# A change to a kernel

A Trainium2 kernel in raw Bass. Each change is traced through the code before it is run; then its result is given, and at the end why.

## The inputs

The reference program's inputs, by name, type and shape:

~~~text
dense_ctx: float32 [512, 16]
ids: int32 [512, 32]
tbl_0: float32 [1000, 16]
tbl_1: float32 [1250, 16]
tbl_2: float32 [1000, 16]
tbl_3: float32 [125000, 16]
tbl_4: float32 [1000, 16]
tbl_5: float32 [1000, 16]
tbl_6: float32 [125000, 16]
tbl_7: float32 [12500, 16]
tbl_8: float32 [1250, 16]
tbl_9: float32 [1000, 16]
tbl_10: float32 [12500, 16]
tbl_11: float32 [125000, 16]
tbl_12: float32 [1000, 16]
tbl_13: float32 [12500, 16]
tbl_14: float32 [12500, 16]
tbl_15: float32 [12500, 16]
tbl_16: float32 [12500, 16]
tbl_17: float32 [1250, 16]
tbl_18: float32 [1000, 16]
tbl_19: float32 [1250, 16]
tbl_20: float32 [1000, 16]
tbl_21: float32 [1250, 16]
tbl_22: float32 [125000, 16]
tbl_23: float32 [1000, 16]
tbl_24: float32 [1000, 16]
tbl_25: float32 [1000, 16]
tbl_26: float32 [1250, 16]
tbl_27: float32 [12500, 16]
tbl_28: float32 [12500, 16]
tbl_29: float32 [12500, 16]
tbl_30: float32 [1250, 16]
tbl_31: float32 [125000, 16]
W_top1: float32 [272, 512]
b_top1: float32 [512]
W_top2: float32 [512, 256]
b_top2: float32 [256]
W_top3: float32 [256, 1]
L0_rec_W0: float32 [128, 1024]
L0_rec_b0: float32 [128]
L0_rec_W1: float32 [128, 2048]
L0_rec_b1: float32 [128]
L0_rec_W2: float32 [128, 2048]
L0_rec_b2: float32 [128]
~~~

## The kernel

This version passes the check below. Lines that stand in the diff are not repeated here, as marked.

~~~python
# ... lines 1 to 4 stand in the diff
FIELDS, EMBED, BATCH = 32, 16, 512
HALF = 64
ROWS = 32
CHUNKS = BATCH // ROWS
N = ROWS * EMBED
GATHERS = FIELDS * ROWS // P
GROUP = 4
TILES = FIELDS * HALF // P
GROUPS = TILES // GROUP
# ... lines 14 to 21 stand in the diff
F32R = mybir.dt.float32r
I32 = mybir.dt.int32
U32 = mybir.dt.uint32
# ... lines 25 to 53 stand in the diff
    return tiles.rearrange("p t o -> p (t o)")
def dlrm_tower(nc, idx_in, row0_in, ident_in, signs_in, columns_in, table, dense, w_cin, w_top1, w_top2, out):
    with ExitStack() as ctx:
        def sb(name, shape, dt=F32):
            return ctx.enter_context(nc.sbuf_tensor(name, shape, dt))
        def psum(name):
            return ctx.enter_context(nc.psum_tensor(name, [P, N], F32))
        def sem(name):
            return ctx.enter_context(nc.semaphore(name))
        x_dram = nc.dram_tensor("x_scratch", (2, 2 * FIELDS, N), F32, kind="Internal").ap()
        idx = sb("idx", [P, CHUNKS * GATHERS], I32)
        row0 = sb("row0", [P, CHUNKS * GATHERS], I32)
        rows_all = sb("rows_all", [P, CHUNKS * GATHERS], I32)
        rows_now = sb("rows_now", [P, 2, GATHERS], I32)
        ident = sb("ident", [P, P])
        signs = sb("signs", [P, 2])
        gathered = sb("gathered", [P, 2, GATHERS, EMBED])
        x_t = sb("x_t", [P, P])
        x_pair = sb("x_pair", [P, 2, TILES, N])
        x_rep = sb("x_rep", [P, N])
        x_rot = sb("x_rot", [P, GROUP, N])
        x_half = sb("x_half", [P, N])
        z = sb("z", [P, Z_SLOTS, GROUP, N])
        z_high = sb("z_high", [P, PAIR_SLOTS, 2, N], F32R)
        z_low = sb("z_low", [P, PAIR_SLOTS, 2, N], F32R)
        zl_full = sb("zl_full", [P, N])
        zl_high = sb("zl_high", [P, N], F32R)
        zl_parts = sb("zl_parts", [P, N], F32R)
        w_sym = sb("w_sym", [P, GROUP + 1, FIELDS, GROUP])
        w_direct = sb("w_direct", [P, TILES, P])
        w_high = sb("w_high", [P, GROUP + TILES, P], F32R)
        w_low = sb("w_low", [P, GROUP + TILES, P], F32R)
        wl_high = sb("wl_high", [P, P], F32R)
        wl_parts = sb("wl_parts", [P, P], F32R)
        columns = sb("columns", [P, 11])
        bias, bt1, bt2, wt3 = columns[:, 0:3], columns[:, 3:7], columns[:, 7:9], columns[:, 9:11]
        kept01 = sb("kept01", [P, 2, N])
        kept2 = sb("kept2", [P, N])
        sum01 = sb("sum01", [P, BATCH])
        sum2 = sb("sum2", [P, BATCH])
        dense_rows = sb("dense_rows", [P, BATCH // P, EMBED])
        dense_t = sb("dense_t", [EMBED, BATCH])
        wt1 = sb("wt1", [P, 2, 512])
        wt1_dense = sb("wt1_dense", [EMBED, 512])
        wt2 = sb("wt2", [P, 4, 256])
        result = sb("result", [1, BATCH])
        hid1 = x_pair[:, 0, 0:4, :]
        hid2 = x_pair[:, 0, 4:6, :]
        w_raw = [x_pair[:, 1, 4 * i:4 * i + 4, :].rearrange("p t n -> p (t n)") for i in range(4)]
        w0_wide = w_raw[2].rearrange("p (f g) -> p f g", f=FIELDS)
        w0_tall = w_raw[3].rearrange("p (f g) -> p f g", g=FIELDS)
        acc0, acc1, acc2 = psum("acc0"), psum("acc1"), psum("acc2")
        h1 = psum("h1")
        h2 = [psum("h2_even"), psum("h2_odd")]
        x_bank = psum("x_bank")
        spare = psum("spare")
        w_bank = [spare, h2[1]]
        top_bank = [h1, h2[0], x_bank, spare]
        idx_here, w0_here, w1_here, w2_here = sem("idx_here"), sem("w0_here"), sem("w1_here"), sem("w2_here")
        ident_here, small_here, top_here = sem("ident_here"), sem("small_here"), sem("top_here")
        wide_made = sem("wide_made")
        rows_made, rows_copied = sem("rows_made"), sem("rows_copied")
        sym_made, w_turned, w_rounded, w_ready = sem("sym_made"), sem("w_turned"), sem("w_rounded"), sem("w_ready")
        w_copied = sem("w_copied")
        dense_here, dense_turned, dense_ready = sem("dense_here"), sem("dense_turned"), sem("dense_ready")
        gather_done = [sem("gather_even"), sem("gather_odd")]
        x_turned, x_copied, x_stored, x0_here = sem("x_turned"), sem("x_copied"), sem("x_stored"), sem("x0_here")
        xp_here = [[sem(f"xp_here_{b}_{k}") for k in range(GROUPS)] for b in range(2)]
# ... lines 122 to 128 stand in the diff
        top1_done, hid1_ready = sem("top1_done"), sem("hid1_ready")
        top2_done, hid2_ready, top3_done = sem("top2_done"), sem("hid2_ready"), sem("top3_done")
        result_ready, out_stored = sem("result_ready"), sem("out_stored")
        def at(first, per_iteration, turn):
            return first if turn is None else first + turn * (2 * per_iteration)
        def all_iterations(eng, iteration):
            for c in range(FIRST):
                iteration(c, None)
            with eng.Fori(0, TURNS) as turn:
                iteration(FIRST, turn)
                iteration(FIRST + 1, turn)
            for c in range(FIRST + 2 * TURNS, CHUNKS + 1):
                iteration(c, None)
        block = ctx.enter_context(nc.Block())
        @block.sync
        def _(sp):
            sp.dma_start(idx[:], idx_in).then_inc(idx_here, 16)
            sp.dma_start(row0[:], row0_in).then_inc(idx_here, 16)
            w0 = w_cin[0].rearrange("o (f g) -> o f g", g=FIELDS)
            for half in range(2):
                sp.dma_start(w0_tall[:, half * FIELDS:(half + 1) * FIELDS, :], w0).then_inc(w0_here, 16)
            sp.dma_start(w_raw[0], w_cin[1]).then_inc(w1_here, 16)
            sp.dma_start(w_raw[1], w_cin[2]).then_inc(w2_here, 16)
            def store_x(c, turn):
                sp.wait_ge(x_copied, at(c + 1, 1, turn))
                for half in range(2):
                    rows = x_dram[c % 2, half * FIELDS:(half + 1) * FIELDS, :]
                    sp.dma_start(rows.rearrange("(q j) (e b) -> (j e) q b", j=GATHERS, b=ROWS),
                                 x_t[:].rearrange("p (q b) -> p q b", b=ROWS)).then_inc(x_stored, 16)
            def load_x0(c, turn):
                sp.wait_ge(x_stored, at(32 * (c + 1), 32, turn))
                x = x_dram[c % 2]
                wide = [FIELDS, GROUP, N]
                sp.dma_start(x_rep[:], x[0:FIELDS].unsqueeze(1).to_broadcast(wide)).then_inc(x0_here, 16)
                for j in range(GROUP):
                    rotated = bass.AP(x.tensor, x.offset + GROUP * j * N, [[N, FIELDS], [N, GROUP], [1, N]])
                    sp.dma_start(x_rot[:, j, :], rotated).then_inc(x0_here, 16)
                sp.dma_start(x_half[:], x[ROT:ROT + FIELDS].unsqueeze(1).to_broadcast(wide)).then_inc(x0_here, 16)
            def load_pair(c, k):
                src = x_dram[c % 2, 2 * GROUP * k:2 * GROUP * (k + 1), :].rearrange("(t a) n -> a t n", a=2)
                for a in range(2):
                    sp.dma_start(x_pair[HALF * a:HALF * (a + 1), c % 2, GROUP * k:GROUP * (k + 1), :],
                                 src[a:a + 1].to_broadcast([HALF, GROUP, N])).then_inc(xp_here[c % 2][k], 16)
            store_x(0, None)
            load_x0(0, None)
            for k in range(GROUPS):
                load_pair(0, k)
            store_x(1, None)
            load_x0(1, None)
            sp.wait_ge(w_turned, W_LOTS)
# ... lines 179 to 185 stand in the diff
                    if k == 2 and c + 2 < CHUNKS:
                        load_x0(c + 2, turn)
                    if c and c + 1 < CHUNKS:
                        sp.wait_ge(z_made, at(used[k], STEPS, turn))
                        load_pair(c + 1, k)
            all_iterations(sp, iteration)
            sp.wait_ge(result_ready, 1)
            sp.dma_start(out.rearrange("b o -> o b"), result[:]).then_inc(out_stored, 16)
            sp.wait_ge(out_stored, 16)
        @block.gpsimd
        def _(pool):
            def copy_rows(c, turn):
                first = c * GATHERS if turn is None else turn * (2 * GATHERS) + c * GATHERS
                nc.gpsimd.tensor_copy(rows_now[:, c % 2, :],
                                      rows_all[:, bass.ds(first, GATHERS)]).then_inc(rows_copied, 1)
                pool.wait_ge(rows_copied, at(c + 1, 1, turn))
            def gather(c, j):
                pool.indirect_dma_start(
                    gathered[:, c % 2, j, :], None, table,
                    bass.IndirectOffsetOnAxis(ap=rows_now[:, c % 2, j:j + 1].bitcast(U32), axis=0),
                ).then_inc(gather_done[c % 2], 16)
            pool.wait_ge(rows_made, 1)
            for c in range(3):
                if c == 2:
                    pool.wait_ge(x_turned, 1)
                copy_rows(c, None)
# ... lines 212 to 225 stand in the diff
            all_iterations(pool, iteration)
        @block.vector
        def _(dve):
            dve.wait_ge(idx_here, 32)
            nc.vector.tensor_tensor(rows_all[:], idx[:], row0[:], ALU.add).then_inc(rows_made, 1)
            def diagonals(raw, first, dims):
                return bass.AP(raw.tensor, raw.offset + first, [list(raw.ap[0])] + dims)
            wide, tall = 2 * FIELDS, FIELDS
            nc.vector.memset(w_sym[:, GROUP], 0.0).then_inc(sym_made, 1)
            dve.wait_ge(wide_made, 2)
            nc.vector.tensor_tensor(
                w_sym[:, 0:GROUP],
                diagonals(w0_wide, 0, [[GROUP, GROUP], [wide + 1, FIELDS], [1, GROUP]]),
                diagonals(w0_tall, 0, [[GROUP * tall, GROUP], [tall + 1, FIELDS], [tall, GROUP]]),
                ALU.add).then_inc(sym_made, 1)
            dve.wait_ge(sym_made, 2)
            nc.vector.tensor_copy(w_sym[:, 0, :, 0], diagonals(w0_wide, 0, [[wide + 1, FIELDS]])).then_inc(sym_made, 1)
            nc.vector.tensor_tensor(
                w_sym[:, GROUP, 0:ROT, 0:3],
                diagonals(w0_wide, ROT, [[wide + 1, ROT], [0, 3]]),
                diagonals(w0_tall, ROT * tall, [[tall + 1, ROT], [0, 3]]),
                ALU.add).then_inc(sym_made, 1)
            dve.wait_ge(small_here, 16 * SMALL)
            for u in range(W_LOTS):
                dve.wait_ge(w_rounded, u + 1)
                if u == 1:
                    op = nc.vector.scalar_tensor_tensor(out=wl_parts[:], in0=wl_high[:].bitcast(F32),
                                                        scalar=signs[:, 1:2], in1=w_bank[1][:, 0:P],
                                                        op0=ALU.mult, op1=ALU.add)
                else:
                    first, n, column = split_weights(u)
                    op = nc.vector.tensor_tensor(flat(w_low[:, first:first + n]), w_bank[u % 2][:, column:],
                                                 flat(w_high[:, first:first + n]).bitcast(F32), ALU.subtract)
# ... lines 259 to 312 stand in the diff
            nc.vector.tensor_copy(result[:], acc2[0:1, :]).then_inc(result_ready, 1)
        @block.scalar
        def _(act):
            act.dma_start(ident[:], ident_in).then_inc(ident_here, 16)
            smalls = [(signs[:], signs_in), (columns[:], columns_in)]
            assert len(smalls) == SMALL
            for dst, src in smalls:
                act.dma_start(dst, src).then_inc(small_here, 16)
            act.dma_start(dense_rows[:], dense.rearrange("(t p) e -> p t e", p=P)).then_inc(dense_here, 16)
            act.wait_ge(w0_here, 32)
# ... lines 323 to 329 stand in the diff
                else:
                    first, n, column = split_weights(u)
                    if column:
                        nc.scalar.activation(flat(w_direct[:, 2 * (u - 2):2 * (u - 1)]), w_bank[u % 2][:, 0:column],
# ... lines 334 to 355 stand in the diff
            def layer_out(layer, chunk, pairs, turn):
                act.wait_ge(pairs_used, at(pairs, SPLITS, turn))
                if layer == 2:
                    relu(kept2[:], acc2, 2).then_inc(kept2_out, 1)
                    return
                acc, h, ready, out_sem = ((acc0, h1, h1_ready, kept0_out),
                                          (acc1, h2[chunk % 2], h2_ready, kept1_out))[layer]
                relu(h[0:HALF, :], acc, layer, 1)
# ... lines 364 to 392 stand in the diff
            assert len(tops) == TOPS
            for dst, src in tops:
                act.dma_start(dst, src).then_inc(top_here, 16)
            all_iterations(act, iteration)
            act.wait_ge(sum2_made, CHUNKS - 1)
            layer_out(2, CHUNKS - 1, SPLITS * CHUNKS, None)
            act.wait_ge(top_here, 16 * TOPS)
            for m in range(4):
                act.wait_ge(top1_done, m + 1)
                nc.scalar.activation(hid1[:, m, :], top_bank[m][:], ACT.Relu, bias=bt1[:, m:m + 1]).then_inc(hid1_ready, 1)
            for m in range(2):
                act.wait_ge(top2_done, m + 1)
                nc.scalar.activation(hid2[:, m, :], (acc0, acc1)[m][:], ACT.Relu, bias=bt2[:, m:m + 1]).then_inc(hid2_ready, 1)
        @block.tensor
        def _(pe):
            def turn_x(c, turn):
                pe.wait_ge(gather_done[c % 2], at(16 * GATHERS * (c // 2 + 1), 8 * GATHERS, turn))
                if c:
                    pe.wait_ge(x_copied, at(c, 1, turn))
                nc.tensor.transpose(x_bank[:, 0:P], gathered[:, c % 2].rearrange("p j e -> p (j e)"),
# ... lines 413 to 418 stand in the diff
                    pe.wait_ge(w1_here, 16)
                elif u == 6:
                    pe.wait_ge(w2_here, 16)
                if u >= 2:
                    pe.wait_ge(w_ready, u - 1)
                if u < 2:
                    flat_sym = w_sym[:].rearrange("o j f i -> o (j f i)")
                    tiles = [flat_sym[:, t * P:(t + 1) * P] for t in (range(GROUP) if u == 0 else [GROUP])]
                else:
                    layer, k = divmod(u - 2, GROUPS)
                    tiles = [w_raw[layer][:, t * P:(t + 1) * P] for t in range(GROUP * k, GROUP * (k + 1))]
# ... lines 430 to 479 stand in the diff
                pe.wait_ge(sum01_made, CHUNKS)
                pe.wait_ge(x_copied, CHUNKS)
                for m in range(4):
                    cols = slice(m * P, (m + 1) * P)
# ... lines 484 to 492 stand in the diff
                                 start=False, stop=True).then_inc(top1_done, 1)
            for k in range(4):
                pe.wait_ge(hid1_ready, k + 1)
                for m in range(2):
                    op = nc.tensor.matmul((acc0, acc1)[m][:], wt2[:, k, m * P:(m + 1) * P], hid1[:, k, :],
                                          start=k == 0, stop=k == 3)
                    if k == 3:
                        op.then_inc(top2_done, 1)
            for k in range(2):
                pe.wait_ge(hid2_ready, k + 1)
                op = nc.tensor.matmul(acc2[0:1, :], wt3[:, k:k + 1], hid2[:, k, :], start=k == 0, stop=k == 1)
            op.then_inc(top3_done, 1)
def kernel(**inputs):
    import concourse.bacc as bacc
    import numpy as np
    from concourse.bass_utils import run_bass_kernel_spmd
    tables = [np.asarray(inputs[f"tbl_{f}"]) for f in range(FIELDS)]
    first = np.concatenate([[0], np.cumsum([t.shape[0] for t in tables])[:-1]]).astype(np.int32)
    lay = lambda a: np.ascontiguousarray(
        a.reshape(CHUNKS, ROWS, P // ROWS, GATHERS).transpose(2, 1, 0, 3).reshape(P, CHUNKS * GATHERS))
    signs = np.zeros((P, 2), np.float32)
    signs[1::GROUP, 0] = -1.0
    signs[2::GROUP, 1] = -1.0
    arrays = {
        "idx": lay(np.asarray(inputs["ids"])),
        "row0": lay(np.broadcast_to(first, (BATCH, FIELDS))),
        "ident": np.eye(P, dtype=np.float32),
        "signs": signs,
        "table": np.concatenate(tables, axis=0),
        "dense_ctx": np.asarray(inputs["dense_ctx"]),
    }
    for i in range(3):
        arrays[f"W{i}"] = np.asarray(inputs[f"L0_rec_W{i}"])
    for name in ("W_top1", "W_top2"):
        arrays[name] = np.asarray(inputs[name])
    per_row = [inputs[name] for name in ("L0_rec_b0", "L0_rec_b1", "L0_rec_b2", "b_top1", "b_top2", "W_top3")]
    arrays["columns"] = np.concatenate([np.asarray(a).reshape(-1, P) for a in per_row], axis=0).T
    arrays = {f"in_{name}": np.ascontiguousarray(a) for name, a in arrays.items()}
    nc = bacc.Bacc("TRN2", target_bir_lowering=False, num_devices=1)
    ap = {name[3:]: nc.dram_tensor(name, a.shape, mybir.dt.from_np(a.dtype), kind="ExternalInput").ap()
          for name, a in arrays.items()}
    out = nc.dram_tensor("out", (BATCH, 1), F32, kind="ExternalOutput").ap()
    dlrm_tower(nc, ap["idx"], ap["row0"], ap["ident"], ap["signs"], ap["columns"], ap["table"], ap["dense_ctx"],
               [ap[f"W{i}"] for i in range(3)], ap["W_top1"], ap["W_top2"], out)
    return run_bass_kernel_spmd(nc, [arrays], core_ids=[0]).results[0]["out"]
~~~

## The check

Each version is built for the chip and then run in the instruction-level simulator with its race detector on. The run must end, and the outputs must be finite and agree with the reference within bounds. A version can fail by a data race, a semaphore race, a deadlock, NaN or inf, wrong values, a read of memory that it has not written, or a refusal by the build. The simulator fills memory that was never written with NaN and refuses most reads of bytes that still belong to an earlier tile.

## Change 1, to the kernel above

~~~diff
--- before.py
+++ after.py
@@ -1,4 +1,5 @@
 from contextlib import ExitStack
+from dataclasses import dataclass
 import concourse.bass as bass
 from concourse import mybir
 P = 128
@@ -14,8 +15,12 @@
 ROT = FIELDS // 2
 Z_SLOTS, PAIR_SLOTS = 3, 5
 W_LOTS = 2 + 2 * GROUPS
+X_LOT = 4
 X0_LOADS, SMALL, TOPS = GROUP + 2, 2, 3
-STEPS, SPLITS, POOLED = 2 * GROUPS + 1, 2 * GROUPS + 2, 2 * GROUPS
+DVE_SPLITS = {(2, 3)}
+STEPS, DIRECTS, SPLITS = 2 * GROUPS + 1, 2 * GROUPS, 2 * GROUPS + 2
+DVES = 2 + len(DVE_SPLITS)
+POOLS = SPLITS - DVES
 FIRST = 2
 TURNS = (CHUNKS - 4 - FIRST + 1) // 2
 F32 = mybir.dt.float32
@@ -25,29 +30,38 @@
 ALU = mybir.AluOpType
 ACT = mybir.ActivationFunctionType
 AX = mybir.AxisListType
-assert N == 512 and TILES == 16 and GROUPS == 4 and STEPS % Z_SLOTS == 0 and SPLITS % PAIR_SLOTS == 0
-def steps(c):
-    layers = [1] * (c < CHUNKS) + [0] * (c + 1 < CHUNKS) + [2] * (c >= 1)
-    if c == 0:
-        g, s, p = 1, 2, 0
-    elif c < CHUNKS:
-        g, s, p = STEPS * c - 3, SPLITS * c - 2, POOLED * c - 4
-    else:
-        g, s, p = STEPS * c - 4, SPLITS * c - 4, POOLED * c - 4
-    out = []
-    for layer in layers:
-        for k in range(1 if layer == 0 else GROUPS):
-            out.append((layer, k, g, s, p))
-            g, s, p = g + 1, s + (2 if layer == 0 else 1), p + (layer != 0)
-    return out
-def pairs_through(g):
-    last = STEPS * (CHUNKS - 1) - 3
-    if g < 3:
-        return 2 + g
-    if g < last:
-        c, k = divmod(g + 3, STEPS)
-        return SPLITS * c - 2 + k + 1 + (k >= GROUPS)
-    return SPLITS * (CHUNKS - 1) - 2 + g - last + 1
+assert N == 512 and TILES == 16 and GROUPS == 4 and STEPS % Z_SLOTS == 0 and 2 * SPLITS % PAIR_SLOTS == 0
+@dataclass
+class Step:
+    layer: int
+    chunk: int
+    k: int
+    group: int
+    split: int
+    direct: int
+    pool: int
+    dve: int
+    @property
+    def by_pool(self):
+        return self.layer != 0 and (self.layer, self.k) not in DVE_SPLITS
+    @property
+    def splits(self):
+        return 2 if self.layer == 0 else 1
+def plan():
+    counts, iterations = [1, 2, 0, 0, 2], []
+    for c in range(CHUNKS + 1):
+        layers = [(1, c)] * (c < CHUNKS) + [(0, c + 1)] * (c + 1 < CHUNKS) + [(2, c - 1)] * (c >= 1)
+        iterations.append([])
+        for layer, chunk in layers:
+            for k in range(1 if layer == 0 else GROUPS):
+                step = Step(layer, chunk, k, *counts)
+                iterations[-1].append(step)
+                more = (1, step.splits, layer != 0, step.by_pool, 0 if step.by_pool else step.splits)
+                counts = [a + b for a, b in zip(counts, more)]
+    return iterations
+START = Step(0, 0, 0, 0, 0, 0, 0, 0)
+PLAN = plan()
+BY_GROUP = {step.group: step for steps in PLAN for step in steps} | {0: START}
 def split_weights(u):
     return (0, GROUP, 0) if u == 0 else (GROUP + 2 * (u - 2), 2, 2 * P)
 def flat(tiles):
@@ -122,7 +136,7 @@
         z_made, last_made = sem("z_made"), sem("last_made")
         high_made, last_high = sem("high_made"), sem("last_high")
         low_dve, low_pool, last_parts = sem("low_dve"), sem("low_pool"), sem("last_parts")
-        pairs_used = sem("pairs_used")
+        pairs_used, direct_used = sem("pairs_used"), sem("direct_used")
         h1_ready, h2_ready = sem("h1_ready"), sem("h2_ready")
         kept0_out, kept1_out, kept2_out = sem("kept0_out"), sem("kept1_out"), sem("kept2_out")
         sum01_made, sum2_made = sem("sum01_made"), sem("sum2_made")
@@ -179,7 +193,7 @@
             for k in range(GROUPS):
                 load_pair(1, k)
             def iteration(c, turn):
-                used = {k: g + 1 for layer, k, g, _, _ in steps(c) if layer == 2}
+                used = {step.k: step.group + 1 for step in PLAN[c] if step.layer == 2}
                 if c + 2 < CHUNKS:
                     store_x(c + 2, turn)
                 for k in range(GROUPS):
@@ -212,14 +226,15 @@
                 for j in range(GATHERS):
                     gather(c, j)
             def iteration(c, turn):
-                split = [(g, s) for layer, _, g, s, _ in steps(c) if layer]
+                split = [step for step in PLAN[c] if step.by_pool]
                 if c + 3 < CHUNKS:
                     pool.wait_ge(x_turned, at(c + 2, 1, turn))
                     copy_rows(c + 3, turn)
-                for n, (g, s) in enumerate(split):
-                    pool.wait_ge(high_made, at(s + 1, SPLITS, turn))
-                    nc.gpsimd.tensor_tensor(z_low[:, s % PAIR_SLOTS], z[:, g % Z_SLOTS, 2:4],
-                                            z_high[:, s % PAIR_SLOTS].bitcast(F32), ALU.subtract).then_inc(low_pool, 1)
+                for n, step in enumerate(split):
+                    pool.wait_ge(high_made, at(step.split + 1, SPLITS, turn))
+                    slot = step.split % PAIR_SLOTS
+                    nc.gpsimd.tensor_tensor(z_low[:, slot], z[:, step.group % Z_SLOTS, 2:4],
+                                            z_high[:, slot].bitcast(F32), ALU.subtract).then_inc(low_pool, 1)
                     if c + 3 < CHUNKS:
                         for j in range(n * GATHERS // len(split), (n + 1) * GATHERS // len(split)):
                             gather(c + 3, j)
@@ -259,54 +274,65 @@
                 op.then_inc(w_ready, 1)
             dve.wait_ge(dense_turned, 1)
             nc.vector.tensor_copy(dense_t[:], w_bank[0][0:EMBED, :]).then_inc(dense_ready, 1)
-            def layer0_products(chunk, g, turn):
-                dve.wait_ge(x0_here, at(X0_LOADS * 16 * (chunk + 1), X0_LOADS * 16, turn))
-                nc.vector.tensor_tensor(z[:, g % Z_SLOTS], x_rep[:].unsqueeze(1).to_broadcast([P, GROUP, N]),
+            def free_slot(step, turn):
+                if step.group < Z_SLOTS:
+                    return
+                last = BY_GROUP[step.group - Z_SLOTS]
+                if last.layer:
+                    dve.wait_ge(direct_used, at(last.direct + 1, DIRECTS, turn))
+                if last.by_pool:
+                    dve.wait_ge(low_pool, at(last.pool + 1, POOLS, turn))
+                else:
+                    dve.wait_ge(low_dve, at(last.dve + last.splits, DVES, turn))
+            def products0(step, turn):
+                dve.wait_ge(x0_here, at(X0_LOADS * 16 * (step.chunk + 1), X0_LOADS * 16, turn))
+                nc.vector.tensor_tensor(z[:, step.group % Z_SLOTS], x_rep[:].unsqueeze(1).to_broadcast([P, GROUP, N]),
                                         x_rot[:], ALU.mult).then_inc(z_made, 1)
                 nc.vector.tensor_tensor(zl_full[:], x_rep[:], x_half[:], ALU.mult).then_inc(last_made, 1)
-            def layer0_low(chunk, g, s, turn):
-                for pair in range(2):
-                    dve.wait_ge(high_made, at(s + pair + 1, SPLITS, turn))
-                    nc.vector.tensor_tensor(z_low[:, (s + pair) % PAIR_SLOTS], z[:, g % Z_SLOTS, 2 * pair:2 * pair + 2],
-                                            z_high[:, (s + pair) % PAIR_SLOTS].bitcast(F32),
-                                            ALU.subtract).then_inc(low_dve, 1)
-                dve.wait_ge(last_high, at(chunk + 1, 1, turn))
-                nc.vector.scalar_tensor_tensor(out=zl_parts[:], in0=zl_high[:].bitcast(F32), scalar=signs[:, 0:1],
-                                               in1=zl_full[:], op0=ALU.mult, op1=ALU.add).then_inc(last_parts, 1)
-            def hidden_products(layer, chunk, k, g, turn):
-                if layer == 1:
+            def products(step, turn):
+                chunk, k = step.chunk, step.k
+                if step.layer == 1:
                     dve.wait_ge(xp_here[chunk % 2][k], at(32 * (chunk // 2 + 1), 16, turn))
                 if k == 0:
-                    dve.wait_ge(h1_ready if layer == 1 else h2_ready, at(chunk + 1, 1, turn))
-                h = h1 if layer == 1 else h2[chunk % 2]
-                nc.vector.tensor_tensor(z[:, g % Z_SLOTS], h[:].unsqueeze(1).to_broadcast([P, GROUP, N]),
+                    dve.wait_ge(h1_ready if step.layer == 1 else h2_ready, at(chunk + 1, 1, turn))
+                h = h1 if step.layer == 1 else h2[chunk % 2]
+                nc.vector.tensor_tensor(z[:, step.group % Z_SLOTS], h[:].unsqueeze(1).to_broadcast([P, GROUP, N]),
                                         x_pair[:, chunk % 2, GROUP * k:GROUP * (k + 1), :],
                                         ALU.mult).then_inc(z_made, 1)
+            def low_parts(step, turn):
+                for i in range(step.splits):
+                    s = step.split + i
+                    tiles = slice(2 * i, 2 * i + 2) if step.layer == 0 else slice(2, 4)
+                    dve.wait_ge(high_made, at(s + 1, SPLITS, turn))
+                    nc.vector.tensor_tensor(z_low[:, s % PAIR_SLOTS], z[:, step.group % Z_SLOTS, tiles],
+                                            z_high[:, s % PAIR_SLOTS].bitcast(F32), ALU.subtract).then_inc(low_dve, 1)
+                if step.layer == 0:
+                    dve.wait_ge(last_high, at(step.chunk + 1, 1, turn))
+                    nc.vector.scalar_tensor_tensor(out=zl_parts[:], in0=zl_high[:].bitcast(F32),
+                                                   scalar=signs[:, 0:1], in1=zl_full[:],
+                                                   op0=ALU.mult, op1=ALU.add).then_inc(last_parts, 1)
             def sum_components(chunk, turn, kept, total, ready, made):
                 dve.wait_ge(ready, at(chunk + 1, 1, turn))
                 first = chunk * ROWS if turn is None else turn * (2 * ROWS) + chunk * ROWS
                 nc.vector.tensor_reduce(total[:, bass.ds(first, ROWS)], kept.rearrange("p (e b) -> p b e", b=ROWS),
                                         AX.X, ALU.add).then_inc(made, 1)
             def iteration(c, turn):
-                todo = steps(c)
                 behind = None
-                for n, (layer, k, g, s, _) in enumerate(todo):
-                    if g >= Z_SLOTS:
-                        dve.wait_ge(pairs_used, at(pairs_through(g - Z_SLOTS), SPLITS, turn))
-                    if layer == 0:
-                        layer0_products(c + 1, g, turn)
-                        behind = g, s
-                    else:
-                        hidden_products(layer, c + 1 - layer, k, g, turn)
-                    if behind and (layer or n + 1 == len(todo)):
-                        layer0_low(c + 1, *behind, turn)
-                        behind = None
+                last = len(PLAN[c]) - 1
+                for n, step in enumerate(PLAN[c]):
+                    free_slot(step, turn)
+                    (products if step.layer else products0)(step, turn)
+                    if behind:
+                        low_parts(behind, turn)
+                    behind = None if step.by_pool else step
+                    if n == last and behind:
+                        low_parts(behind, turn)
                     if n == 1 and c >= 1:
                         sum_components(c - 1, turn, kept01[:, (c - 1) % 2], sum01, kept1_out, sum01_made)
-                    if n == min(GROUPS, len(todo) - 1) and c >= 2:
+                    if n == min(5, last) and c >= 2:
                         sum_components(c - 2, turn, kept2[:], sum2, kept2_out, sum2_made)
-            layer0_products(0, 0, None)
-            layer0_low(0, 0, 0, None)
+            products0(START, None)
+            low_parts(START, None)
             all_iterations(dve, iteration)
             sum_components(CHUNKS - 1, None, kept2[:], sum2, kept2_out, sum2_made)
             dve.wait_ge(top3_done, 1)
@@ -323,7 +349,14 @@
             for half in range(2):
                 nc.scalar.activation(w0_wide[:, :, half * FIELDS:(half + 1) * FIELDS], w0_tall[:, 0:FIELDS, :],
                                      ACT.Copy).then_inc(wide_made, 1)
+            def copy_x(c, turn):
+                act.wait_ge(x_turned, at(c + 1, 1, turn))
+                if c:
+                    act.wait_ge(x_stored, at(32 * c, 32, turn))
+                nc.scalar.activation(x_t[:], x_bank[:, 0:P], ACT.Copy).then_inc(x_copied, 1)
             for u in range(W_LOTS):
+                if u == X_LOT:
+                    copy_x(0, None)
                 act.wait_ge(w_turned, u + 1)
                 if u == 1:
                     op = nc.scalar.activation(wl_high[:], w_bank[1][:, 0:P], ACT.Copy)
@@ -334,22 +367,18 @@
                                              ACT.Copy).then_inc(w_copied, 1)
                     op = nc.scalar.activation(flat(w_high[:, first:first + n]), w_bank[u % 2][:, column:], ACT.Copy)
                 op.then_inc(w_rounded, 1)
-            def copy_x(c, turn):
-                act.wait_ge(x_turned, at(c + 1, 1, turn))
-                if c:
-                    act.wait_ge(x_stored, at(32 * c, 32, turn))
-                nc.scalar.activation(x_t[:], x_bank[:, 0:P], ACT.Copy).then_inc(x_copied, 1)
-            def round_pair(g, s, first, turn):
-                act.wait_ge(z_made, at(g + 1, STEPS, turn))
-                if s >= PAIR_SLOTS:
-                    act.wait_ge(pairs_used, at(s - PAIR_SLOTS + 1, SPLITS, turn))
-                nc.scalar.activation(z_high[:, s % PAIR_SLOTS], z[:, g % Z_SLOTS, first:first + 2],
-                                     ACT.Copy).then_inc(high_made, 1)
-            def round_layer0(chunk, g, s, turn):
-                round_pair(g, s, 0, turn)
-                round_pair(g, s + 1, 2, turn)
-                act.wait_ge(last_made, at(chunk + 1, 1, turn))
-                nc.scalar.activation(zl_high[:], zl_full[:], ACT.Copy).then_inc(last_high, 1)
+            def high_parts(step, turn):
+                act.wait_ge(z_made, at(step.group + 1, STEPS, turn))
+                for i in range(step.splits):
+                    s = step.split + i
+                    tiles = slice(2 * i, 2 * i + 2) if step.layer == 0 else slice(2, 4)
+                    if s >= PAIR_SLOTS:
+                        act.wait_ge(pairs_used, at(s - PAIR_SLOTS + 1, SPLITS, turn))
+                    nc.scalar.activation(z_high[:, s % PAIR_SLOTS], z[:, step.group % Z_SLOTS, tiles],
+                                         ACT.Copy).then_inc(high_made, 1)
+                if step.layer == 0:
+                    act.wait_ge(last_made, at(step.chunk + 1, 1, turn))
+                    nc.scalar.activation(zl_high[:], zl_full[:], ACT.Copy).then_inc(last_high, 1)
             def relu(dst, acc, layer, half=None):
                 rows = slice(None) if half is None else slice(HALF * half, HALF * (half + 1))
                 return nc.scalar.activation(dst, acc[rows, :], ACT.Relu, bias=bias[rows, layer:layer + 1])
@@ -364,29 +393,24 @@
                 relu(h[HALF:P, :], acc, layer, 1).then_inc(ready, 1)
                 relu(kept01[HALF * layer:HALF * (layer + 1), chunk % 2], acc, layer, 0).then_inc(out_sem, 1)
             def iteration(c, turn):
-                todo = steps(c)
-                ends = {layer: s + (2 if layer == 0 else 1) for layer, _, _, s, _ in todo}
-                for n, (layer, _, g, s, _) in enumerate(todo):
-                    if n == 2 and c >= 2:
-                        layer_out(2, c - 2, todo[0][3], turn)
-                    if n == 6:
+                ends = {step.layer: step.split + step.splits for step in PLAN[c]}
+                for n, step in enumerate(PLAN[c]):
+                    if n == 3 and c >= 2:
+                        layer_out(2, c - 2, PLAN[c][0].split, turn)
+                    if n == 7:
                         layer_out(1, c, ends[1], turn)
                         if c + 2 < CHUNKS:
                             copy_x(c + 2, turn)
-                    if n == 7 and 0 in ends:
+                    if n == 8:
                         layer_out(0, c + 1, ends[0], turn)
-                    if layer == 0:
-                        round_layer0(c + 1, g, s, turn)
-                    else:
-                        round_pair(g, s, 2, turn)
+                    high_parts(step, turn)
                 if c == 0:
                     layer_out(1, 0, ends[1], None)
                     copy_x(2, None)
                     layer_out(0, 1, ends[0], None)
-            copy_x(0, None)
             act.wait_ge(small_here, 16 * SMALL)
-            round_layer0(0, 0, 0, None)
-            layer_out(0, 0, 2, None)
+            high_parts(START, None)
+            layer_out(0, 0, START.splits, None)
             copy_x(1, None)
             tops = [(wt1[:], w_top1[0:2 * P, :].rearrange("(k p) n -> p k n", p=P)), (wt1_dense[:], w_top1[2 * P:, :]),
                     (wt2[:], w_top2.rearrange("(k p) n -> p k n", p=P))]
@@ -413,6 +437,8 @@
                                     ident[:]).then_inc(x_turned, 1)
             pe.wait_ge(ident_here, 16)
             for u in range(W_LOTS):
+                if u == X_LOT:
+                    turn_x(0, None)
                 if u == 0:
                     pe.wait_ge(sym_made, 4)
                 elif u == 2:
@@ -430,50 +456,55 @@
                 for i, tile in enumerate(tiles):
                     op = nc.tensor.transpose(w_bank[u % 2][:, i * P:(i + 1) * P], tile, ident[:])
                 op.then_inc(w_turned, 1)
-            turn_x(0, None)
             pe.wait_ge(dense_here, 16)
             pe.wait_ge(w_ready, W_LOTS - 1)
             for i in range(BATCH // P):
                 op = nc.tensor.transpose(w_bank[0][0:EMBED, i * P:(i + 1) * P], dense_rows[:, i, :], ident[:])
             op.then_inc(dense_turned, 1)
-            def direct_pair(acc, w, zs, start=False):
+            acc = [acc0, acc1, acc2]
+            def direct_pair(step, turn):
+                if step.k == 0 and step.chunk:
+                    pe.wait_ge(kept1_out if step.layer == 1 else kept2_out, at(step.chunk, 1, turn))
+                pe.wait_ge(z_made, at(step.group + 1, STEPS, turn))
+                lot = GROUPS * (step.layer - 1) + step.k
                 for i in range(2):
-                    nc.tensor.matmul(acc[:], w[:, i], zs[:, i], start=start and i == 0, stop=False)
-            def split_pair(acc, w_tile, s, start=False, stop=False):
-                slot = s % PAIR_SLOTS
-                for part, (w, zs) in enumerate(((w_high, z_high), (w_low, z_high), (w_high, z_low))):
-                    for i in range(2):
-                        op = nc.tensor.matmul(acc[:], w[:, w_tile + i], zs[:, slot, i],
-                                              start=start and part == i == 0, stop=stop and part == 2 and i == 1)
-                op.then_inc(pairs_used, 1)
-            def layer0(chunk, s, turn):
-                if chunk:
-                    pe.wait_ge(kept0_out, at(chunk, 1, turn))
-                for pair in range(2):
-                    pe.wait_ge(low_dve, at(2 * chunk + pair + 1, 2, turn))
-                    if pair == 1:
-                        pe.wait_ge(last_parts, at(chunk + 1, 1, turn))
+                    op = nc.tensor.matmul(acc[step.layer][:], w_direct[:, 2 * lot + i], z[:, step.group % Z_SLOTS, i],
+                                          start=step.k == i == 0, stop=False)
+                op.then_inc(direct_used, 1)
+            def split_pairs(step, turn):
+                if step.layer == 0 and step.chunk:
+                    pe.wait_ge(kept0_out, at(step.chunk, 1, turn))
+                for pair in range(step.splits):
+                    if step.by_pool:
+                        pe.wait_ge(low_pool, at(step.pool + 1, POOLS, turn))
+                    else:
+                        pe.wait_ge(low_dve, at(step.dve + pair + 1, DVES, turn))
+                    if step.layer == 0 and pair == 1:
+                        pe.wait_ge(last_parts, at(step.chunk + 1, 1, turn))
                         nc.tensor.matmul(acc0[:], wl_parts[:], zl_parts[:], start=False, stop=False)
-                    split_pair(acc0, 2 * pair, s + pair, start=pair == 0, stop=pair == 1)
-            def hidden(layer, chunk, k, g, s, p, turn):
-                acc = acc1 if layer == 1 else acc2
-                if k == 0 and chunk:
-                    pe.wait_ge(kept1_out if layer == 1 else kept2_out, at(chunk, 1, turn))
-                lot = GROUPS * (layer - 1) + k
-                pe.wait_ge(z_made, at(g + 1, STEPS, turn))
-                direct_pair(acc, w_direct[:, 2 * lot:2 * lot + 2], z[:, g % Z_SLOTS, 0:2], start=k == 0)
-                pe.wait_ge(low_pool, at(p + 1, POOLED, turn))
-                split_pair(acc, GROUP + 2 * lot, s, stop=k + 1 == GROUPS)
+                    slot = (step.split + pair) % PAIR_SLOTS
+                    tile = 2 * pair if step.layer == 0 else GROUP + 2 * (GROUPS * (step.layer - 1) + step.k)
+                    first = step.layer == pair == 0
+                    last = pair == 1 or step.k + 1 == GROUPS
+                    for part, (w, zs) in enumerate(((w_high, z_high), (w_low, z_high), (w_high, z_low))):
+                        for i in range(2):
+                            op = nc.tensor.matmul(acc[step.layer][:], w[:, tile + i], zs[:, slot, i],
+                                                  start=first and part == i == 0, stop=last and part == 2 and i == 1)
+                    op.then_inc(pairs_used, 1)
             def iteration(c, turn):
-                for n, (layer, k, g, s, p) in enumerate(steps(c)):
-                    if layer == 0:
-                        layer0(c + 1, s, turn)
-                    else:
-                        hidden(layer, c + 1 - layer, k, g, s, p, turn)
+                behind = PLAN[c - 1][-1] if 2 <= c < CHUNKS else None
+                for n, step in enumerate(PLAN[c]):
+                    if step.layer:
+                        direct_pair(step, turn)
+                    if behind:
+                        split_pairs(behind, turn)
+                    behind = step
                     if n == 3 and c + 2 < CHUNKS:
                         turn_x(c + 2, turn)
                     if n == 2 and c == CHUNKS:
                         top1_first()
+                if c in (0, CHUNKS - 1):
+                    split_pairs(behind, turn)
             def top1_first():
                 pe.wait_ge(top_here, 16 * TOPS)
                 pe.wait_ge(dense_ready, 1)
@@ -484,9 +515,10 @@
                     nc.tensor.matmul(top_bank[m][:], wt1_dense[:, cols], dense_t[:], start=True, stop=False)
                     nc.tensor.matmul(top_bank[m][:], wt1[:, 0, cols], sum01[:], start=False, stop=False)
             pe.wait_ge(w_ready, W_LOTS)
-            layer0(0, 0, None)
+            split_pairs(START, None)
             turn_x(1, None)
             all_iterations(pe, iteration)
+            split_pairs(PLAN[CHUNKS][-1], None)
             pe.wait_ge(sum2_made, CHUNKS)
             for m in range(4):
                 nc.tensor.matmul(top_bank[m][:], wt1[:, 1, m * P:(m + 1) * P], sum2[:],
~~~

### Trace

1. Hunks in order, without judgement.
   - Header: adds `X_LOT`, `DVE_SPLITS`, `DIRECTS`, `DVES`, `POOLS`, `Step`, `plan()`, `PLAN`, `BY_GROUP`.
   - Semaphores: adds `direct_used`.
   - SP: `used` comes from `PLAN`.
   - Pool: works on `by_pool` steps only and writes `z_low`.
   - DVE: `free_slot` replaces the `pairs_used` wait. `low_parts` also serves (2,3). The `sum2` reduction moves to n=5.
   - ACT: `copy_x(0)` moves to lot 4; `high_parts` replaces two functions; `layer_out` calls move to n=3, 7, 8.
   - PE: `turn_x(0)` moves to lot 4. Direct matmuls are issued before the previous step's splits, with a flush at c 0 and 15 and after the loop.

2. Counts. Constants are STEPS 9, DIRECTS 8, SPLITS 10, DVES 3, POOLS 7, TURNS 5.
   - `counts` starts at (group 1, split 2, direct 0, pool 0, dve 2).
   - After c=0: (6, 8, 4, 4, 4).
   - After c=1: (15, 18, 12, 11, 7).
   - After c=2: (24, 28, 20, 18, 10).
   - The differences from c=1 on are 9, 10, 8, 7, 3, which equal the constants.
   - c=15 has 8 steps and c=16 has 4. Splits total 8 + 140 + 8 + 4 = 160 = `SPLITS * CHUNKS`.
   - Slots repeat: 9 % 3 = 0 and 10 % 5 = 0. The order of fields in `more` matches `Step`.

3. Loop joins. In `iteration(2, turn)`, does a look back into `PLAN[1]` scale? Group 15 looks at group 12 (layer 2, k1, pool 9, direct 9), so it waits `low_pool` 10+14t and `direct_used` 10+16t. Iteration 1+2t has exactly those numbers. PE's `behind = PLAN[1][-1]` has dve 6 and split 17, so it waits `low_dve` 7+6t in slot 2. For c=3, `PLAN[2][-1]` has split 27, also slot 2. Sound.

4. z slots. Readers of z are ACT (`high_parts`), Pool or DVE (low part), and PE (`direct_pair`, tiles 0:2).
   - `free_slot` waits `direct_used` and the low part of group-3. The low part itself waited `high_made`, so the ACT read is behind it.
   - Layer 0 has no direct reader; `last.dve + last.splits` covers both pairs. Group 3 looks at START and waits `low_dve` 2.
   - The rewrite of z no longer needs PE's splits done, since these read `z_high`, `z_low` and, for layer 0, `zl_parts`, not z.

5. Does dropping DVE's `pairs_used` wait expose `z_low` or `zl_parts`? The low part waits `high_made` s+1. ACT issued that activation after `pairs_used` s-4, so PE is finished with slot s-5. For `zl_parts`, chunk 1 has splits 6 and 7: ACT waits `pairs_used` 2 for split 6, which START's second pair gives after the `wl_parts` matmul. The Trainium skill states that matmuls complete in program order. Later chunks wait for s-4, while the previous layer 0 ended at s-9+1. `zl_high` is rewritten by ACT after the same wait. Closed by `act.wait_ge(pairs_used, at(s - PAIR_SLOTS + 1, SPLITS, turn))`.

6. `zl_full` is rewritten by DVE in `products0`. ACT's read is covered by DVE's earlier `last_high` wait; DVE's own read is an older instruction on its strict FIFO queue, followed by many waits on later results.
   The read-after-write on DVE is also fenced: `last_high` implies `last_made`, and `high_made` implies `z_made`. The Trainium skill warns that program order alone does not make such a read safe; here a semaphore round trip does.

7. PE accumulation. `start=step.k == i == 0` opens acc1 or acc2 in the direct matmul, and `first = step.layer == pair == 0` opens acc0 only. `last` is pair 1 of layer 0, or k=3. Does a direct matmul open acc2 before the delayed split of the previous chunk? The delayed split runs at n=0 and direct layer 2 at n=5 (n=4 for c=15). At c=16, where layer 2 is at n=0, c=15 flushed it. The three accumulators are separate banks, so interleaved groups do not clear each other's bits. Tile indices reach 4+2*7+1 = 19 of 20 and 15 of 16.

8. Accumulator handover. acc1: direct k=0 waits `kept1_out`. acc2: `kept2_out`. acc0: split waits `kept0_out`. Each semaphore rises on the last ACT read of its bank. `layer_out` waits `pairs_used` through that layer's last split, and all its direct matmuls are earlier in PE's queue.

9. Deadlock, middle trip.
   - ACT n=3 waits all splits of the previous iteration; PE issues the delayed one after direct 0, which needs only z 0.
   - ACT n=7 needs split 3, issued at PE n=4, with no direct in layer 0. `copy_x` needs `turn_x` at PE n=3.
   - ACT n=8 needs split 4, issued after direct 5. z 5 needs low 2 and direct 2; direct 5 needs `kept2_out` from ACT n=3. `low_dve` for step 4 comes after products 5, which does not wait for it.
   - High 8 needs `pairs_used` S+5, already reached at n=8. DVE then issues low 8 at the end of the iteration.
   - Products 2 of the next trip waits `low_dve` of step 8, already issued.
   Closed.

10. Deadlock, ends.
    - c=0: ACT's high 4 needs `pairs_used` 2 and 3; split 0 follows direct 1. Afterwards `layer_out(0, 1)` needs 8, given by the flush at c=0.
    - c=15: n=7 exists, so `layer_out(1, 15)` runs and sets `h2_ready` 16.
    - c=16: PE direct 0 waits `kept2_out` 15 from ACT n=3. Could high 2 need PE first? Its z needs step 7 of c=15, whose direct is done, and its pair needs S-2. The c=15 flush gives S=156. No cycle.
    - DVE at n=3 issues its low part, then waits `kept2_out` 15, which precedes high 3 on ACT. ACT's last `layer_out` waits `sum2_made` 15, then 160; PE supplies 160 by the split after the loop.

11. Moved `turn_x(0)` and `copy_x(0)`. PE at lot 4 needs `gather_done`; Pool's gathers of chunk 0 depend on `rows_made`, the first DVE instruction. ACT at lot 4 has handled lots 0 to 3, which PE issued before the turn. `x_bank` is not in `w_bank`. Pool's third chunk waits `x_turned` 1, now earlier. SP's early x loads fill `x_pair` slot 0, while `w_raw` is slot 1, guarded by `sp.wait_ge(w_turned, W_LOTS)`.

12. Moved ACT and DVE pieces.
    - h1 is rewritten at n=8 after ACT saw `z_made` of step 7; DVE read h1 at steps 0 to 3.
    - `h2[c % 2]` was last read in iteration c-1.
    - `kept01` of the same parity is summed at DVE n=1, before z 7.
    - `kept2` is rewritten at ACT n=3 after z 2 of this trip, while its sum was n=5 of the previous trip.
    - `x_dram[c % 2]` is rewritten after `copy_x(c + 2)` at n=7, when layer 1's loads have been consumed.
    - `load_x0(2)` at c=0 follows `x_copied` 3, which ACT gives after `last_made` 2.
    - At c=16, `top1_first` waits `sum01_made` 16, so h1 and h2 even are free while DVE reads h2 odd.

13. Pool. Gathers divide as `n * GATHERS // len(split)` over 4, 7 or 8 steps and always total 8. Its `x_turned` c+2 wait is met by the previous trip. `low_dve` and `low_pool` each have one incrementing engine. DVE writing F32R `z_low` from SBUF operands is the form layer 0 already used; all operands start at partition 0. ACT and DVE access no PSUM from Pool.

14. Weighing. No fault is found. The riskiest new access is DVE rewriting a z slot while PE's splits for that step may still be outstanding; it closes on `dve.wait_ge(direct_used, ...)` with the low-part wait. The next risk, the c=16 handover of acc2, closes on `if c in (0, CHUNKS - 1)`. The forecast is that the version passes.

Verdict before the run: it passes the check (chance of passing: 92 in 100).

### Result

The version passed the check.

## Why change 1 passed

A near version deadlocked:

~~~text
DeadlockException: Deadlock detected!
simulate(): machine quiescent with 6 timeline(s) still parked — deadlock:
  Core 0: PE waits for ACT, ACT waits for PE.
  The program has branches, so an instruction said to be still to come may never run.
  Core 0: PE is stuck at I-2619 (EventSemaphore, just before kernel.py:471): kept2_out (Sem145) is 14 and must be >= 15. ACT I-1675 (Activation, kernel.py:384) would add 1, but ACT is stuck at it; 1 more instruction would add to it.
[cut]
~~~

From that version to this one:

~~~diff
--- before.py
+++ after.py
@@ -493,5 +493,5 @@
                     op.then_inc(pairs_used, 1)
             def iteration(c, turn):
-                behind = PLAN[c - 1][-1] if c >= 2 else None
+                behind = PLAN[c - 1][-1] if 2 <= c < CHUNKS else None
                 for n, step in enumerate(PLAN[c]):
                     if step.layer:
@@ -504,5 +504,5 @@
                     if n == 2 and c == CHUNKS:
                         top1_first()
-                if c == 0:
+                if c in (0, CHUNKS - 1):
                     split_pairs(behind, turn)
             def top1_first():
~~~

The place most easily broken is the handover of `acc2` into the last iteration. PE runs each step's splits one step late, after the next step's `direct_pair`. For c = 2 to 15 the delayed layer 2 splits follow a layer 1 direct pair, which waits on `kept1_out`. At c = 16 the first step is layer 2 itself, chunk 15, k = 0, and waits for `kept2_out` 15. ACT gives that in `layer_out(2, 14)`, which waits for `pairs_used` at `PLAN[c][0].split` = 156. The 156th increment is the split of `PLAN[15][-1]`.

`if c in (0, CHUNKS - 1)` issues that split at the end of c = 15, and `2 <= c < CHUNKS` keeps c = 16 from repeating it.

The near version left it as `behind` at c = 16, after the direct pair. Its message shows PE at `kept2_out` 14, needing 15, with ACT stuck at the instruction that would add 1. The message does not name ACT's wait; by the code it is likely `pairs_used` 156 with only 155 given. The rule comes from the code: PE's queue is in order, so a wait must not stand ahead of the work that satisfies it through another engine.

On a chip. No chip run of this version is shown, and a pass in the simulator leaves that open.

The trace in hindsight. Step 10 decided it, with step 7's "where layer 2 is at n=0, c=15 flushed it"; step 14 ranked this handover second. Three side claims are false.

Step 5: "the previous layer 0 ended at s-9+1". For chunk 2, s = 12 and the previous layer 0 used splits 6 and 7, ending at `pairs_used` 8 = s-4. The wait equals it exactly; s-8 holds from chunk 3 on (22 against 14).

Step 13: "over 4, 7 or 8 steps". Gathers are issued only for c up to 12, where `split` has 4 steps at c = 0 and 7 otherwise; never 8.

Step 9: direct 0 "needs only z 0". For layer 1, k = 0, it also waits for `kept1_out` c, which ACT gave at n=7 of the trip before (for c = 1, after its c = 0 steps), so no cycle arises.

None of the three changes the finding. For the simulator, the pass settles the race and deadlock doubts on z slots, `zl_parts` and both ends.

To carry over. When one engine's work is delayed behind the next step's instruction, check the peeled first and last iterations, where the layer order differs, for a next instruction whose wait needs the delayed work through another engine.
